# A change to a kernel

A Trainium2 kernel in raw Bass. Each change is traced through the code before it is run; then its result is given, and at the end why.

## The reference

~~~python
import numpy as np
import jax
import jax.numpy as jnp
def _softmax(x, axis=-1):
    return jax.nn.softmax(x, axis=axis)
def _gelu(x):
    return jax.nn.gelu(x, approximate=True)
def _silu(x):
    return jax.nn.silu(x)
def _sigmoid(x):
    return jax.nn.sigmoid(x)
def _layernorm(x, axis=-1, eps=1e-05):
    m = jnp.mean(x, axis=axis, keepdims=True)
    v = jnp.var(x, axis=axis, keepdims=True)
    return (x - m) / jnp.sqrt(v + eps)
def _scatter_add(tgt, idx, src, axis=0):
    return tgt.at[idx].add(src)
def _segment_sum(src, seg, n):
    return jax.ops.segment_sum(src, seg, n)
kernel_name = 'mk_gnn_preln_d1_gnn_r32_4bff94'
def setup_inputs(seed: int=0):
    np.random.seed(seed)
    _w = jnp.asarray
    def _rec_inputs():
        import jax
        import jax.numpy as jnp
        _gk = jax.random.key(seed)
        x = -1.686e-05 + 1 * jax.random.normal(jax.random.fold_in(_gk, 1), (3125, 160), jnp.float32)
        _s = jax.random.randint(jax.random.fold_in(_gk, 2), (25000,), 0, 3125, jnp.int32)
        _d = jax.random.randint(jax.random.fold_in(_gk, 3), (25000,), 0, 3125, jnp.int32)
        _loop = jnp.arange(3125, dtype=jnp.int32)
        src = jnp.concatenate([_s, _d, _loop])
        dst = jnp.concatenate([_d, _s, _loop])
        _o = jnp.argsort(dst, stable=True)
        src = src[_o]
        dst = dst[_o]
        edge_attr_4 = -0.000107899 + 1.00008 * jax.random.normal(jax.random.fold_in(_gk, 11), (53125, 4), jnp.float32)
        edge_attr_8 = jax.random.uniform(jax.random.fold_in(_gk, 12), (53125, 8), jnp.float32, 0.0, 1)
        return (x, src, dst, edge_attr_4, edge_attr_8)
    x, src, dst, edge_attr_4, edge_attr_8 = _rec_inputs()
    def _L0_gnn_setup():
        import jax, jax.numpy as jnp
        import numpy as np
        N = 50000
        E = 25000
        MUL0 = 64
        MUL1 = 32
        NB = 8
        HID = 64
        WNUM = MUL0 + MUL0 + MUL1 + MUL1
        D_IN = MUL0 + 3 * MUL1
        AVG_DEG = E / N
        key = jax.random.key(seed)
        ks = jax.random.split(key, 16)
        p = lambda i, s: jax.random.normal(ks[i], s, jnp.float32)
        return {'node_features': p(0, (N, D_IN)), 'edge_sh': p(1, (E, 4)), 'edge_embed': jax.random.uniform(ks[2], (E, NB), jnp.float32), 'W1_s': p(3, (MUL0, MUL0)), 'W1_v': p(4, (MUL1, MUL1)), 'fc_w1': p(5, (NB, HID)), 'fc_b1': jnp.zeros((HID,), jnp.float32), 'fc_w2': p(6, (HID, WNUM)) * 0.1, 'fc_b2': jnp.zeros((WNUM,), jnp.float32), 'W2_s': p(7, (96, 96)), 'W2_v': p(8, (96, MUL1)), 'Wsc_s': p(9, (MUL0, 96)), 'Wsc_v': p(10, (MUL1, MUL1)), 'edge_index': jax.random.randint(ks[11], (2, E), 0, N)}
    _L0_gnn_all = _L0_gnn_setup()
    _L0_gnn_in = {k: v for k, v in _L0_gnn_all.items() if k in ('W1_s', 'W1_v', 'fc_w1', 'fc_b1', 'fc_w2', 'fc_b2', 'W2_s', 'W2_v', 'Wsc_s', 'Wsc_v')}
    del _L0_gnn_all
    return {'x': x, 'src': src, 'dst': dst, 'edge_attr_4': edge_attr_4, 'edge_attr_8': edge_attr_8, 'L0_gnn_W1_s': _L0_gnn_in['W1_s'], 'L0_gnn_W1_v': _L0_gnn_in['W1_v'], 'L0_gnn_fc_w1': _L0_gnn_in['fc_w1'], 'L0_gnn_fc_b1': _L0_gnn_in['fc_b1'], 'L0_gnn_fc_w2': _L0_gnn_in['fc_w2'], 'L0_gnn_fc_b2': _L0_gnn_in['fc_b2'], 'L0_gnn_W2_s': _L0_gnn_in['W2_s'], 'L0_gnn_W2_v': _L0_gnn_in['W2_v'], 'L0_gnn_Wsc_s': _L0_gnn_in['Wsc_s'], 'L0_gnn_Wsc_v': _L0_gnn_in['Wsc_v']}
def reference(x, src, dst, edge_attr_4, edge_attr_8, L0_gnn_W1_s, L0_gnn_W1_v, L0_gnn_fc_w1, L0_gnn_fc_b1, L0_gnn_fc_w2, L0_gnn_fc_b2, L0_gnn_W2_s, L0_gnn_W2_v, L0_gnn_Wsc_s, L0_gnn_Wsc_v):
    import jax
    import jax.numpy as jnp
    def _L0_gnn_ref(node_features, edge_sh, edge_embed, W1_s, W1_v, fc_w1, fc_b1, fc_w2, fc_b2, W2_s, W2_v, Wsc_s, Wsc_v, edge_index):
        import jax, jax.numpy as jnp
        import numpy as np
        N = 50000
        E = 25000
        MUL0 = 64
        MUL1 = 32
        NB = 8
        HID = 64
        WNUM = MUL0 + MUL0 + MUL1 + MUL1
        D_IN = MUL0 + 3 * MUL1
        AVG_DEG = E / N
        n = node_features.shape[0]
        s = node_features[:, :MUL0]
        v = node_features[:, MUL0:].reshape(n, MUL1, 3)
        xs = s @ W1_s / np.sqrt(MUL0)
        xv = jnp.einsum('nmc,mk->nkc', v, W1_v) / np.sqrt(MUL1)
        src, dst = (edge_index[0], edge_index[1])
        sh0 = edge_sh[:, 0]
        sh1 = edge_sh[:, 1:4]
        w = jax.nn.silu(edge_embed @ fc_w1 + fc_b1) @ fc_w2 + fc_b2
        w_ss = w[:, :MUL0]
        w_sv = w[:, MUL0:2 * MUL0]
        w_vs = w[:, 2 * MUL0:2 * MUL0 + MUL1]
        w_vv = w[:, 2 * MUL0 + MUL1:]
        xs_e = xs[src]
        xv_e = xv[src]
        m0_a = w_ss * xs_e * sh0[:, None]
        m1_a = (w_sv * xs_e)[:, :, None] * sh1[:, None, :]
        m1_b = w_vs[:, :, None] * xv_e * sh0[:, None, None]
        m0_b = w_vv * jnp.einsum('emc,ec->em', xv_e, sh1) / np.sqrt(3.0)
        msg = jnp.concatenate([m0_a, m0_b, m1_a.reshape(-1, MUL0 * 3), m1_b.reshape(-1, MUL1 * 3)], axis=1)
        agg = jax.ops.segment_sum(msg, dst, num_segments=n) / np.sqrt(AVG_DEG)
        agg_s = agg[:, :96]
        agg_v = agg[:, 96:].reshape(n, 96, 3)
        out_s = agg_s @ W2_s / np.sqrt(96.0)
        out_v = jnp.einsum('nmc,mk->nkc', agg_v, W2_v) / np.sqrt(96.0)
        out_s = out_s + s @ Wsc_s / np.sqrt(MUL0)
        out_v = out_v + jnp.einsum('nmc,mk->nkc', v, Wsc_v) / np.sqrt(MUL1)
        scalars = jax.nn.silu(out_s[:, :MUL0])
        gates = jax.nn.silu(out_s[:, MUL0:MUL0 + MUL1])
        gated = out_v * gates[:, :, None]
        feats = jnp.concatenate([scalars, gated.reshape(n, MUL1 * 3)], axis=1)
        return node_features + feats
    edge_index = jnp.stack([src, dst])
    h = jnp.maximum(_layernorm(x, axis=-1), 0.0)
    x = x + _L0_gnn_ref(h, edge_attr_4, edge_attr_8, L0_gnn_W1_s, L0_gnn_W1_v, L0_gnn_fc_w1, L0_gnn_fc_b1, L0_gnn_fc_w2, L0_gnn_fc_b2, L0_gnn_W2_s, L0_gnn_W2_v, L0_gnn_Wsc_s, L0_gnn_Wsc_v, edge_index)
    return x
_drawn_inputs = setup_inputs
def setup_inputs(seed=0):
    import zlib
    import numpy as np
    out = dict(_drawn_inputs(seed))
    spreads = {'L0_gnn_fc_b1': (0.0, 0.1), 'L0_gnn_fc_b2': (0.0, 0.1)}
    factors = {}
    for name, (base, spread) in spreads.items():
        noise = np.random.default_rng([zlib.crc32(name.encode()), seed]).standard_normal(out[name].shape)
        drawn = base * np.exp(spread * noise) if base else spread * noise
        out[name] = jnp.asarray(drawn.astype(out[name].dtype))
    for name, factor in factors.items():
        out[name] = (out[name] * factor).astype(out[name].dtype)
    return out
~~~

## The kernel

This version passes the check below. Parts that the changes do not touch are left out, as marked.

~~~python
from contextlib import ExitStack
import concourse.bass as bass
from concourse import mybir
F32 = mybir.dt.float32
I32 = mybir.dt.int32
ALU = mybir.AluOpType
ACT = mybir.ActivationFunctionType
AX = mybir.AxisListType
N = 3125
E = 53125
D = 160
S0, V0, NC = 64, 32, 3
VD = V0 * NC
NB, HID, WN = 8, 64, 192
TE = 128
QT = 4
NQ = -(-E // (TE * QT))
NT = NQ * QT
EP = NT * TE
SLOTS = 4
NI = NQ // SLOTS
WIN = 12
AC = 4
NTN = 125
NN = N // NTN
WIDE = 112
G = 5
NG = NN // G
LEAD = 3
EPS = 1e-5
DVE_CLEAR = 5120
WARM_NODES = 17
PC = 320
RAW_FROM, RAW_TO = 1, NI - 1
NR = RAW_TO - RAW_FROM
RG = 6
HEAD_RAW = 3
assert NR % RG == 0
NS, ROWS = 6, 32
SLOW_FROM = NI - NS
NA, ACT_ROWS = 3, 18
ACT_FROM = NI - NA
LAST = E - (NT - 1) * TE
FETCHED = [((SLOW_FROM + m) * SLOTS + 1) * QT + QT - 1 for m in range(NS)] + [
# ... lines 45 to 47 left out
def build(nc, x, src_raw, src_t, src_q, dst_t, dst_q, sh_t, emb_t, w1s, w1v, fc1, fb1, fc2, fb2, w2s, w2v, wscs, wscv, out):
    ctx = ExitStack()
    with ctx:
        def sb(name, shape, dt=F32):
            return ctx.enter_context(nc.sbuf_tensor(name, shape, dt))
        def sem(name):
            return ctx.enter_context(nc.semaphore(name))
# ... lines 55 to 75 left out
        M = sb("M", [128, QT, WIN])
        S = sb("S", [128, 2, QT, WIN, 4])
# ... lines 78 to 81 left out
        ps = ctx.enter_context(nc.psum_tensor("ps", [128, 8, 512], F32))
# ... lines 83 to 85 left out
        zero = sb("zero", [128, 1])
        slow = sb("slow", [128, NS + NA + 1, D])
        slow_i = sb("slow_i", [1, len(FETCHED) * TE], I32)
        raw_flat = sb("raw", [128, NR * D])
# ... lines 90 to 94 left out
        table = nc.dram_tensor("table", [N, D], F32, kind="Internal").ap()
        agg_v = agg[:, 0:N * AC].rearrange("p (n c) -> p n c", c=AC)
        xv = x.rearrange("(t p) d -> p t d", p=NTN)
        tablev = table.rearrange("(t p) d -> p t d", p=NTN)
        def vec(ap):
            return ap.rearrange("p (m c) -> p c m", c=NC)
        tmp = ctx.enter_context(ExitStack())
        def sbt(name, shape, dt=F32):
            return tmp.enter_context(nc.sbuf_tensor(name, shape, dt))
# ... lines 104 to 123 left out
        s_raw = [sem(f"s_raw{g}") for g in range(NR // RG)]
        s_slow, s_src, s_rstat, s_rmv, s_rstd2, s_rinv = (sem("s_" + n) for n in ("slow", "src", "rstat", "rmv", "rstd2", "rinv"))
        s_idx, s_dq, s_wn, s_wo, s_oz = (sem("s_" + n) for n in ("idx", "dq", "wn", "wo", "oz"))
        s_pz, s_ident, s_iota, s_zero, s_cact, s_clear = (
# ... lines 128 to 134 left out
        node_loads = [
            (w_s[0:S0, 0:S0], w1s), (w_s[0:S0, S0:], wscs),
            (w_v_in[:, 0, :], w1v.unsqueeze(1).broadcast_to([V0, NC, V0])),
            (w_v_in[:, 1, :], wscv.unsqueeze(1).broadcast_to([V0, NC, V0])),
        ]
        other_loads = [
# ... lines 141 to 146 left out
        TABLE_IN = 32 * len(stores)
        def hT_ps(t):
            return ps[0:VD, t % 4, 0:2 * NTN].rearrange("p (a n) -> p a n", a=2)
        def prod_ps(t):
            return ps[0:NTN, 4 + (t // 2) % 3, 256 * (t % 2):256 * (t % 2) + S0 + 128]
        minb_ps, most_ps = ps[:, 7, 0:NT], ps[0:1, 3, 0:NQ]
        def pair_ps(k):
            return ps[0:NTN, 4 + k % 3, :].rearrange("p (t d) -> p t d", d=256)[:, :, 0:D]
        def node_sp(sp):
            sp.dma_start(raw_i[:, :], src_raw).then_inc(s_rawi, 16)
            for g in range(NG):
                for lo, hi in ((0, WIDE), (WIDE, NTN)):
                    sp.dma_start(x_sb[lo:hi, g * G:g * G + G, :], xv[lo:hi, g * G:g * G + G, :]).then_inc(s_x[g], 16)
            sp.dma_start(src_sb[:, :], src_t).then_inc(s_src, 16)
            sp.dma_start(dq[:, :, :], dst_q).then_inc(s_dq, 16)
            sp.dma_start(dst_sb[:, :], dst_t).then_inc(s_idx, 16)
            for m, t in enumerate(FETCHED):
                sp.dma_start(slow_i[:, m * TE:m * TE + TE], src_q[t:t + 1, :]).then_inc(s_slow, 16)
            sp.dma_start(sh_sb[:, :, :], sh_t).then_inc(s_idx, 16)
            sp.wait_ge(s_oz, 1)
            for dst, w in other_loads:
                sp.dma_start(dst, w).then_inc(s_wo, 16)
            for t0, t1, pairs in stores:
                sp.wait_ge(s_sb, pairs)
                for lo, hi in ((0, WIDE), (WIDE, NTN)):
                    sp.dma_start(tablev[lo:hi, t0:t1, :], prod[lo:hi, t0:t1, :]).then_inc(s_tabw, 16)
            sp.wait_ge(s_spread, 1)
        def node_pool(pool):
            nc.gpsimd.memset(ident[:, :], 0.0).then_inc(s_ident, 1)
            pool.wait_ge(s_ident, 1)
            nc.gpsimd.affine_select(out=ident[:, :], in_=ident[:, :], compare_op=ALU.not_equal, fill=1.0, base=0,
                                    pattern=[[-1, 128]], channel_multiplier=1).then_inc(s_ident, 1)
# ... lines 179 to 183 left out
            nc.gpsimd.memset(dstrel[:, NT:], 0.0)
            nc.gpsimd.memset(slow[:, NS + NA, :], 0.0)
            nc.gpsimd.iota(iota[:, :], pattern=[[1, WIN]], base=0, channel_multiplier=0,
                           allow_small_or_imprecise_dtypes=True).then_inc(s_iota, 1)
            pool.wait_ge(s_rawi, 16)
            for r in range(NR):
                nc.gpsimd.indirect_dma_start(
                    raw[:, r, :], None, x,
                    bass.IndirectOffsetOnAxis(ap=raw_i[:, r:r + 1], axis=0)).then_inc(s_raw[r // RG], 16)
            pool.wait_ge(s_src, 16)
            pool.wait_ge(s_spread, 1)
        def node_act(act):
            for dst, w in node_loads:
                act.dma_start(dst, w).then_inc(s_wn, 16)
            act.wait_ge(s_zero, 2)
            nc.scalar.activation(root[:, :], eps[0:NTN, :], ACT.Sqrt)
            nc.scalar.copy(emb[:, :, :], zero[:, 0:1].unsqueeze(2).broadcast_to([128, SLOTS, 2 * TE]))
            act.wait_ge(s_own, 2)
            act.wait_ge(s_wn, 16 * len(node_loads))
# ... lines 203 to 207 left out
            def h_columns(t):
                act.wait_ge(s_hT, t + 1)
                nc.scalar.activation(hT[:, t, :, :], hT_ps(t), ACT.Relu).then_inc(s_hTsb, 1)
            def products(k):
                t1 = min(2 * k + 2, NN)
                act.wait_ge(s_prod, t1)
                nc.scalar.copy(prod[:, 2 * k:t1, :], pair_ps(k)[:, 0:t1 - 2 * k, :]).then_inc(s_sb, 1)
            def clear(lo, hi):
                nc.scalar.copy(agg[:, lo:hi], zero[:, 0:1].broadcast_to([128, hi - lo])).then_inc(s_cact, 1)
            def std(g):
                act.wait_ge(s_stat, g + 1)
                sl = slice(g * G, g * G + G)
                nc.scalar.activation(rstd[:, sl], meanvar[:, sl, 1], ACT.Sqrt, bias=eps[0:NTN, 0:1]).then_inc(s_std, 1)
            def raw_std(g):
                act.wait_ge(s_rmv, g + 1)
                sl = slice(g * RG, g * RG + RG)
                nc.scalar.activation(raw_rstd[:, sl], raw_mv[:, sl, 1], ACT.Sqrt, bias=eps[:, 0:1]).then_inc(s_rstd2, 1)
# ... lines 225 to 238 left out
        def node_dve(dve):
            chain = [0]
            def link(ins):
                chain[0] += 1
                ins.then_inc(s_dve, 1)
                dve.wait_ge(s_dve, chain[0])
            def tile_stats(g):
                dve.wait_ge(s_x[g], 32)
                for t in range(g * G, g * G + G):
                    nc.vector.bn_stats(stats[:, t, :], x_sb[:, t, :]).then_inc(s_tstat, 1)
            def mean_and_variance(g):
                dve.wait_ge(s_tstat, g * G + G)
                for t in range(g * G, g * G + G):
                    ins = nc.vector.bn_aggr(meanvar[:, t, :], stats[:, t, :])
                ins.then_inc(s_stat, 1)
            def scale_and_bias(g):
                sl = slice(g * G, g * G + G)
                dve.wait_ge(s_std, g + 1)
                link(nc.vector.reciprocal(rstd[:, sl], rstd[:, sl]))
                nc.vector.scalar_tensor_tensor(nmr[:, sl], meanvar[:, sl, 0], -1.0, rstd[:, sl],
                                               ALU.mult, ALU.mult).then_inc(s_rstd, 1)
                dve.wait_ge(s_rstd, g + 1)
            def normalised(g):
                for t in range(g * G, g * G + G):
                    nc.vector.tensor_scalar(z_sb[:, t, :], x_sb[:, t, :], rstd[:, t:t + 1], nmr[:, t:t + 1],
                                            ALU.mult, ALU.add).then_inc(s_z, 1)
            def minima():
                dve.wait_ge(s_dq, 16)
                dve.wait_ge(s_iota, 1)
                nc.vector.tensor_reduce(dmax[:, :], dq[:, :, :], AX.X, ALU.max)
                link(nc.vector.tensor_reduce(dmin[:, :], dq[:, :, :], AX.X, ALU.min))
                link(nc.vector.scalar_tensor_tensor(early[:, :], dmin[:, :], -float(SLOTS),
                                                    qrow[:, :].broadcast_to([NQ, QT]), ALU.mult, ALU.add))
                nc.vector.tensor_tensor(spread[:, :], dmax[:, :], dmin[:, :], ALU.subtract)
                link(nc.vector.tensor_scalar(early[:, :], early[:, :], float(NTN * (SLOTS * (LEAD - 1) - 2)), float(WIN),
                                             ALU.is_gt, ALU.mult))
                link(nc.vector.tensor_tensor(spread[:, :], spread[:, :], early[:, :], ALU.add))
                nc.vector.tensor_tensor(diag[:, :, :], dmin[:, :].unsqueeze(1).broadcast_to([NQ, NQ, QT]),
                                        ident[0:NQ, 0:NQ].unsqueeze(2).broadcast_to([NQ, NQ, QT]), ALU.mult)
                nc.vector.tensor_reduce(most[:, :], spread[:, :], AX.X, ALU.max).then_inc(s_mm, 1)
            def output_weights():
                dve.wait_ge(s_wo, 16 * len(other_loads))
                dve.wait_ge(s_wn, 16 * len(node_loads))
                nc.vector.tensor_tensor(w_own[:, :, :], w_v_in[:, 1, :].unsqueeze(1).broadcast_to([VD, NC, V0]),
                                        own_c[:, :].unsqueeze(2).broadcast_to([VD, NC, V0]), ALU.mult)
                for ap, k in ((wo_v[:, :], c), (wo_s[0:96, :], c), (wo_s[96:128, :], c * 3.0 ** -0.5)):
                    nc.vector.tensor_scalar_mul(ap, ap, k)
            def raw_moments(g):
                dve.wait_ge(s_raw[g], 16 * RG)
                for r in range(g * RG, g * RG + RG):
                    nc.vector.bn_stats(raw_stats[:, r, :], raw[:, r, :]).then_inc(s_rstat, 1)
                dve.wait_ge(s_rstat, g * RG + RG)
                for r in range(g * RG, g * RG + RG):
                    ins = nc.vector.bn_aggr(raw_mv[:, r, :], raw_stats[:, r, :])
                ins.then_inc(s_rmv, 1)
            def raw_scale(g):
                sl = slice(g * RG, g * RG + RG)
                dve.wait_ge(s_rstd2, g + 1)
                nc.vector.reciprocal(raw_rstd[:, sl], raw_rstd[:, sl])
                nc.vector.tensor_copy(raw_mean[:, sl], raw_mv[:, sl, 0]).then_inc(s_rinv, 1)
            def windows():
                dve.wait_ge(s_idx, 32)
                dve.wait_ge(s_minb, 1)
                nc.vector.scalar_tensor_tensor(dstrel[:, 0:NT], dst_sb[:, :], float(WIN), minb_ps,
                                               ALU.add, ALU.subtract)
                nc.vector.tensor_scalar_add(base[:, :], minb_ps[0:1, :], -float(WIN)).then_inc(s_base, 1)
            def passes_needed():
                dve.wait_ge(s_row, 1)
                link(nc.vector.tensor_reduce(widest[:, :], most_ps, AX.X, ALU.max))
                nc.vector.tensor_scalar_add(widest_i[:, :], widest[:, :], 1.0).then_inc(s_spread, 1)
                dve.wait_ge(s_base, 1)
                dve.wait_ge(s_spread, 1)
            nc.vector.memset(zero[:, :], 0.0).then_inc(s_zero, 1)
            nc.vector.memset(eps[:, :], EPS).then_inc(s_zero, 1)
            nc.vector.memset(ps[64:96, 0:4, 0:2 * NTN], 0.0)
            nc.vector.memset(ps[64:96, 0, 2 * TE:3 * TE], 0.0).then_inc(s_pz, 1)
            nc.vector.memset(ones[:, :], 1.0).then_inc(s_ones, 1)
            nc.vector.memset(w_s[S0:VD, :], 0.0)
            b, c = V0 ** -0.5, (2.0 / 96.0) ** 0.5
            nc.vector.memset(w_tab[:, V0 * NC:], 0.0).then_inc(s_own, 1)
            dve.wait_ge(s_ident, 2)
            link(nc.vector.tensor_reduce(own_c[:, :], ident[0:VD, 0:VD].rearrange("p (m c) -> p c m", c=NC),
                                         AX.X, ALU.add))
            nc.vector.tensor_scalar_mul(own_c[:, :], own_c[:, :], b).then_inc(s_own, 1)
            tile_stats(0)
            mean_and_variance(0)
            for g in range(NG):
                if g + 1 < NG:
                    tile_stats(g + 1)
                    mean_and_variance(g + 1)
                scale_and_bias(g)
                normalised(g)
            minima()
            raw_moments(0)
            windows()
            passes_needed()
            output_weights()
            for g in range(1, HEAD_RAW):
                raw_moments(g)
            nc.vector.memset(agg[:, 0:DVE_CLEAR], 0.0).then_inc(s_clear, 1)
            for g in range(HEAD_RAW):
                raw_scale(g)
            dve.wait_ge(s_rinv, HEAD_RAW)
            dve.wait_ge(s_clear, 1)
            dve.wait_ge(s_iota, 2)
            dve.wait_ge(s_cact, 1)
        def node_pe(pe):
            pe.wait_ge(s_ident, 2)
            for _ in range(WARM_NODES):
                nc.tensor.matmul(ps[:, 7, 0:128], ident[:, :], ident[:, :], start=True, stop=True)
            pe.wait_ge(s_pz, 1)
            for t in range(NN + 2):
                if t < NN:
                    pe.wait_ge(s_z, t + 1)
                    if t >= 4:
                        pe.wait_ge(s_hTsb, t - 3)
                    nc.tensor.transpose(hT_ps(t)[0:S0, 0, :], z_sb[:, t, 0:S0], ident[0:NTN, 0:NTN])
                    nc.tensor.transpose(hT_ps(t)[:, 1, :], z_sb[:, t, S0:D],
                                        ident[0:NTN, 0:NTN]).then_inc(s_hT, 1)
                if t >= 2:
                    u = t - 2
                    if u == 0:
                        pe.wait_ge(s_scaled, 1)
                    pe.wait_ge(s_hTsb, u + 1)
                    if u >= 6:
                        pe.wait_ge(s_sb, u // 2 - 2)
                    nc.tensor.matmul(prod_ps(u)[:, 0:128], hT[:, u, 0, :], w_s[:, 0:128], start=True, stop=True)
                    nc.tensor.matmul(prod_ps(u)[:, S0:S0 + 128], hT[:, u, 1, :], w_tab[:, :],
                                     start=True, stop=True).then_inc(s_prod, 1)
            pe.wait_ge(s_ones, 1)
            pe.wait_ge(s_mm, 1)
            nc.tensor.matmul(minb_ps, ones[:, :], diag.rearrange("p q t -> p (q t)"),
                             start=True, stop=True).then_inc(s_minb, 1)
            nc.tensor.transpose(most_ps, most[:, :], ident[0:NQ, 0:NQ]).then_inc(s_row, 1)
            pe.wait_ge(s_hTsb, NN)
            pe.wait_ge(s_sb, (NN + 1) // 2)
            pe.wait_ge(s_wo, 16 * len(other_loads))
            pe.wait_ge(s_spread, 1)
        tmp.close()
        gath = sb("gath", [128, SLOTS, QT, D])
        P = sb("P", [128, 2, QT, PC])
        hr = sb("hr", [128, D])
        hrT = sb("hrT", [VD, 2, TE])
        aggT = sb("aggT", [128, AC, NTN])
        hTt = sb("hTt", [VD, 2, NTN])
        gates = [sb(f"gates{k}", [NTN, V0]) for k in range(3)]
        xh = [sb(f"xh{k}", [NTN, D]) for k in range(3)]
        res = [sb(f"res{k}", [NTN, D]) for k in range(3)]
        p_emb = [sem(f"p_emb{h}") for h in range(SLOTS // 2)]
        p_gath = [sem(f"p_gath{u}") for u in range(SLOTS)]
        p_last = [sem(f"p_last{j}") for j in range(QT)]
        p_slow = [sem(f"p_slow{m}") for m in range(len(FETCHED))]
        p_hidps, p_hid, p_w, p_prod, p_S, p_out, p_agg, p_win = (
            sem("p_" + n) for n in ("hidps", "hid", "w", "prod", "S", "out", "agg", "win"))
        p_rstat, p_rmv, p_rstd, p_rinv, p_rsub, p_rh = (
            sem("p_" + n) for n in ("rstat", "rmv", "rstd", "rinv", "rsub", "rh"))
        p_prime, p_seed, p_M = (sem("p_" + n) for n in ("prime", "seed", "M"))
        n_cols, n_ps, n_act, n_xh, n_xlast, n_gate, n_res, n_out = (
            sem("n_" + n) for n in ("cols", "ps", "act", "xh", "xlast", "gate", "res", "out"))
        pass_sems = p_emb + p_gath + p_last + p_slow + [p_rstat, p_rmv, p_rstd, p_rinv, p_rsub, p_rh, p_prime, p_seed, p_M, p_hidps, p_hid, p_w, p_prod, p_S, p_out, p_agg, p_win,
                                      n_cols, n_ps, n_act, n_xh, n_xlast, n_gate, n_res, n_out]
        def hid_ps(u):
            return ps[:, u % 2, 0:2 * TE]
        rawT_ps = ps[0:VD, 0, 2 * TE:4 * TE].rearrange("p (a n) -> p a n", a=2)
        raw_ps = ps[:, 0, 2 * TE:2 * TE + D]
        def landed(i, u):
            whole = (i + 1) * (16 * QT)
            if u == 1 and isinstance(i, int) and i >= SLOW_FROM:
                return whole - 16 * (i - SLOW_FROM + 1)
            if u == 2 and isinstance(i, int) and i >= ACT_FROM:
                return whole - 16 * (i - ACT_FROM + 1)
            if u < SLOTS - 1 or isinstance(i, int) and i < RAW_FROM:
                return whole
            return i * (16 * QT - 16) + 16 * (QT + RAW_FROM - 1)
        def w_ps(u):
            return ps[:, 2 + 2 * (u % 2):4 + 2 * (u % 2), :].rearrange("p b (j w) -> p (b j) w", j=2)
        def out_ps(u):
            return ps[:, 6 + u % 2, 0:QT * WIN * AC].rearrange("p (j n c) -> p j n c", j=QT, c=AC)
        def last_ps(j):
            lo = WIN * AC * (j % 2) * (j < 2)
            return ps[:, (2, 2, 3, 7)[j], lo:lo + WIN * AC].rearrange("p (n c) -> p n c", c=AC)
        o_ps = [ps[0:NTN, 7, 2 * TE:2 * TE + WN], ps[0:NTN, 1, 0:WN], ps[0:NTN, 0, 0:WN]]
        def of(t):
            return 0 if not isinstance(t, int) or t < NN - 2 else t - (NN - 3)
        node_sp(nc.sync)
        node_pool(nc.gpsimd)
        node_act(nc.scalar)
        node_dve(nc.vector)
        node_pe(nc.tensor)
        end = nc.values_load(widest_i[0:1, 0:1], min_val=1, max_val=N + WIN,
                             skip_runtime_bounds_check_because="dst lies in [0, N)")
        def passes():
            with nc.Block() as block:
                @block.sync
                def _(sp):
                    def embeddings(i, u):
                        q = i * SLOTS + u
                        if i > 0:
                            sp.wait_ge(p_hidps, q - SLOTS + 2)
                        sp.dma_start(emb[0:2 * NB, u:u + 2, :], emb_t[:, q * 2 * TE:(q + 2) * 2 * TE].rearrange(
                            "p (u e) -> p u e", u=2)).then_inc(p_emb[u // 2], 16)
                    def store(t):
                        sp.wait_ge(n_res, t + 1)
                        sp.dma_start(out[bass.ds(t * NTN, NTN), :], res[of(t)][:, :]).then_inc(n_out, 16)
                    def fetch(m, p, r):
                        sp.dma_start(slow[p:p + 1, m, :], table[bass.ds(r, 1), :]).then_inc(p_slow[m], 16)
                    def indices(n0, n1):
                        return nc.values_load_multi_w_load_instructions(
                            slow_i[0:1, n0:n1], engines=[mybir.EngineType.SP], min_val=0, max_val=N - 1,
                            skip_runtime_bounds_check_because="src lies in [0, N)")[1]
                    for i in range(NI):
                        n0 = ROWS * (i - 1)
                        n1 = min(n0 + ROWS, NS * TE)
                        for u in range(SLOTS):
                            if u % 2 == 0:
                                embeddings(i, u)
                            if i == 1 and u == 0:
                                sp.wait_ge(s_slow, 16 * len(FETCHED))
                                sp.wait_ge(s_tabw, TABLE_IN)
                            if 0 <= n0 < n1:
                                if u == 0:
                                    idx = indices(n0, n1)
                                for n in range(n0 + ROWS * u // SLOTS, min(n0 + ROWS * (u + 1) // SLOTS, n1)):
                                    fetch(n // TE, n % TE, idx[n - n0])
                            if i == NI - 2 and u == 0:
                                m = NS + NA
                                for p, r in enumerate(indices(m * TE, m * TE + LAST)):
                                    fetch(m, p, r)
                            if i > LEAD and u == SLOTS - 1:
                                store(i - LEAD - 1)
                    store(NN - 3)
                    store(NN - 2)
                    sp.wait_ge(n_res, NN)
                    sp.dma_start(out[N - NTN:N - NTN + WIDE, :], res[2][0:WIDE, :]).then_inc(n_out, 16)
                    sp.wait_ge(n_out, 16 * NN + 16)
                @block.gpsimd
                def _(pool):
                    pool.wait_ge(s_tabw, TABLE_IN)
                    for q in range(NQ):
                        u = q % SLOTS
                        if q >= SLOTS and q % 2 == 0:
                            pool.wait_ge(p_prod, q - SLOTS + 2)
                            pool.wait_ge(p_w, q - 1)
                        raw_tile = u == SLOTS - 1 and q // SLOTS >= RAW_FROM
                        slow_tile = u == 1 and q // SLOTS >= SLOW_FROM or u == 2 and q // SLOTS >= ACT_FROM
                        for j in range(QT - raw_tile - slow_tile):
                            t = q * QT + j
                            arrived = p_gath[u] if q < NQ - 1 else p_last[j]
                            nc.gpsimd.indirect_dma_start(
                                gath[:, u, j, :], None, table,
                                bass.IndirectOffsetOnAxis(ap=src_sb[:, t:t + 1], axis=0)).then_inc(arrived, 16)
                    for u in range(SLOTS):
                        pool.wait_ge(p_gath[u], landed(NI - 1 - u // (SLOTS - 1), u))
                    for j in range(QT - 1):
                        pool.wait_ge(p_last[j], 16)
                @block.scalar
                def _(act):
                    def node_columns(t, added):
                        act.wait_ge(p_agg, added)
                        if not (isinstance(t, int) and t == 0):
                            act.wait_ge(n_ps, t)
                        nc.scalar.copy(aggT[:, :, :], agg[:, bass.ds(t * (NTN * AC), NTN * AC)].rearrange(
                            "p (n c) -> p c n", c=AC))
                        nc.scalar.copy(hTt.rearrange("p a n -> p (a n)"),
                                       hT_flat[:, bass.ds(t * (2 * NTN), 2 * NTN)]).then_inc(n_cols, 1)
                    def node_tile(t):
                        k = of(t)
                        act.wait_ge(n_ps, t + 1)
                        if not (isinstance(t, int) and (t == 0 or k)):
                            act.wait_ge(n_out, t * 16)
                        nc.scalar.activation(gates[k][:, :], o_ps[k][:, S0:96], ACT.Silu)
                        nc.scalar.activation(res[k][:, 0:S0], o_ps[k][:, 0:S0], ACT.Silu).then_inc(n_act, 1)
                    def step(i, u, tile=None):
                        q = i * SLOTS + u
                        act.wait_ge(p_hidps, q + 1)
                        if not (isinstance(i, int) and q < 2):
                            act.wait_ge(p_w, q - 1)
                        ins = nc.scalar.activation(hid[:, u % 2, :, :].rearrange("p g e -> p (g e)"), hid_ps(u), ACT.Silu,
                                                   bias=fb1_sb[:, 0:1])
                        if i >= SLOW_FROM and u == 0:
                            act.wait_ge(p_slow[i - SLOW_FROM], 16 * TE)
                            act.wait_ge(p_prod, q - 2)
                            ins = nc.scalar.copy(gath[:, 1, QT - 1, :], slow[:, i - SLOW_FROM, :])
                        if i >= ACT_FROM and u == 1:
                            act.wait_ge(p_slow[NS + i - ACT_FROM], 16 * TE)
                            act.wait_ge(p_prod, q - 2)
                            ins = nc.scalar.copy(gath[:, 2, QT - 1, :], slow[:, NS + i - ACT_FROM, :])
                        if i >= RAW_TO and u == 2:
                            act.wait_ge(p_slow[NS + NA], 16 * LAST)
                            act.wait_ge(p_prod, q - 2)
                            ins = nc.scalar.copy(gath[:, SLOTS - 1, QT - 1, :], slow[:, NS + NA, :])
                        with_raw = RAW_FROM <= i < RAW_TO
                        if with_raw and u == 0:
                            ins = nc.scalar.copy(hrT[:, :, :], rawT_ps)
                        if with_raw and u == 2:
                            act.wait_ge(p_prod, q - 2)
                            ins = nc.scalar.copy(gath[:, SLOTS - 1, QT - 1, :], raw_ps)
                        ins.then_inc(p_hid, 1)
                        if isinstance(i, int) and i == 0 and u < 2:
                            act.wait_ge(p_prime, 2 * u + 2)
                        else:
                            act.wait_ge(p_prod, q - 1)
                        nc.scalar.copy(w_ps(u)[:, :, 0:WN],
                                       fb2_sb[:, :].unsqueeze(1).broadcast_to([128, QT, WN])).then_inc(p_seed, 1)
                        if tile is not None and u == 0:
                            node_columns(tile, q * QT - 2 * QT)
                        if tile is not None and u == 1:
                            node_tile(tile)
                        if 1 <= i:
                            fetch_rows(i, u)
                    rows = []
                    def fetch_rows(i, u):
                        n0 = ACT_ROWS * (i - 1)
                        n1 = min(n0 + ACT_ROWS, NA * TE)
                        if n0 >= n1:
                            return
                        if u == 0:
                            if i == 1:
                                act.wait_ge(s_slow, 16 * len(FETCHED))
                                act.wait_ge(s_tabw, TABLE_IN)
                            rows[:] = nc.values_load_multi_w_load_instructions(
                                slow_i[0:1, NS * TE + n0:NS * TE + n1], engines=[mybir.EngineType.Activation], min_val=0,
                                max_val=N - 1, skip_runtime_bounds_check_because="src lies in [0, N)")[1]
                        for n in range(n0 + ACT_ROWS * u // SLOTS, min(n0 + ACT_ROWS * (u + 1) // SLOTS, n1)):
                            m, p = NS + n // TE, n % TE
                            act.dma_start(slow[p:p + 1, m, :], table[bass.ds(rows[n - n0], 1), :]).then_inc(p_slow[m], 16)
                    def raw_std(g):
                        act.wait_ge(p_rmv, g - HEAD_RAW + 1)
                        sl = slice(g * RG, g * RG + RG)
                        nc.scalar.activation(raw_rstd[:, sl], raw_mv[:, sl, 1], ACT.Sqrt,
                                             bias=eps[:, 0:1]).then_inc(p_rstd, 1)
                    for i in range(LEAD + 1):
                        for u in range(SLOTS):
                            step(i, u, i - LEAD if i >= LEAD else None)
                        if i == 1:
                            for g in range(HEAD_RAW, NR // RG):
                                raw_std(g)
                    for i in range(LEAD + 1, NI):
                        for u in range(SLOTS):
                            step(i, u, i - LEAD)
                    node_columns(NN - 2, (NQ - 2) * QT)
                    node_tile(NN - 2)
                    node_tile(NN - 1)
                    act.wait_ge(n_res, NN)
                    act.dma_start(out[N - NTN + WIDE:N, :], res[2][WIDE:NTN, :]).then_inc(n_out, 16)
                @block.vector
                def _(dve):
                    nc.vector.tensor_scalar_add(dstrel[:, 0:NT], dstrel[:, 0:NT], -float(WIN))
                    nc.vector.tensor_scalar(base[:, :], base[:, :], float(WIN), float(N - 1),
                                            ALU.add, ALU.min).then_inc(p_win, 1)
                    dve.wait_ge(p_win, 1)
                    nc.vector.tensor_scalar_mul(base_i[:, :], base[:, :], float(AC)).then_inc(p_win, 1)
                    dve.wait_ge(p_win, 2)
                    def matches(q):
                        t = q * QT
                        if not (isinstance(q, int) and q == 0):
                            dve.wait_ge(p_S, q)
                        nc.vector.tensor_tensor(M[:, :, :], iota[:, :].unsqueeze(1).broadcast_to([128, QT, WIN]),
                                                dstrel[:, bass.ds(t, QT)].unsqueeze(2).broadcast_to([128, QT, WIN]),
                                                ALU.is_equal).then_inc(p_M, 1)
                    def selectors(q, u):
                        dve.wait_ge(p_M, q + 1)
                        nc.vector.tensor_tensor(
                            S[:, u % 2, :, :, :], M[:, :, :].unsqueeze(3).broadcast_to([128, QT, WIN, 4]),
                            sh_sb[:, bass.ds(q * QT, QT), :].unsqueeze(2).broadcast_to([128, QT, WIN, 4]),
                            ALU.mult).then_inc(p_S, 1)
                    def products(i, q, u):
                        dve.wait_ge(p_gath[u], landed(i, u))
                        dve.wait_ge(p_w, q + 1)
                        w, g, pu = w_ps(u), gath[:, u, :, :], P[:, u % 2, :, :]
                        nc.vector.tensor_tensor(pu[:, :, 0:128].rearrange("p j (a m) -> p j a m", a=2),
                                                w[:, :, 0:128].rearrange("p j (a m) -> p j a m", a=2),
                                                g[:, :, 0:S0].unsqueeze(2).broadcast_to([128, QT, 2, S0]), ALU.mult)
                        for a in range(2):
                            lo = 128 + V0 * a
                            ins = nc.vector.tensor_tensor(
                                pu[:, :, 128:PC].rearrange("p j (c a m) -> p j c a m", c=NC, a=2)[:, :, :, a, :],
                                w[:, :, lo:lo + V0].unsqueeze(2).broadcast_to([128, QT, NC, V0]),
                                g[:, :, S0:D].rearrange("p j (c m) -> p j c m", c=NC), ALU.mult)
                        ins.then_inc(p_prod, 1)
                    def last_products(j):
                        u = SLOTS - 1
                        if j < QT - 1:
                            dve.wait_ge(p_last[j], 16)
                        dve.wait_ge(p_w, NQ)
                        w, g, pj = w_ps(u)[:, j, :], gath[:, u, j, :], P[:, u % 2, j, :]
                        nc.vector.tensor_tensor(
                            pj[:, 0:128].rearrange("p (a m) -> p a m", a=2),
                            w[:, 0:128].rearrange("p (a m) -> p a m", a=2),
                            g[:, 0:S0].unsqueeze(1).broadcast_to([128, 2, S0]), ALU.mult)
                        nc.vector.tensor_tensor(
                            pj[:, 128:PC].rearrange("p (c a m) -> p c a m", c=NC, a=2),
                            w[:, 128:WN].rearrange("p (a m) -> p a m", a=2).unsqueeze(1).broadcast_to([128, NC, 2, V0]),
                            g[:, S0:D].rearrange("p (c m) -> p c m", c=NC).unsqueeze(2).broadcast_to([128, NC, 2, V0]),
                            ALU.mult).then_inc(p_prod, 1)
                    def columns(q):
                        return nc.values_load_multi_w_load_instructions(
                            base_i[0:1, bass.ds(q * QT, QT)], engines=[mybir.EngineType.DVE], min_val=0,
                            max_val=(N - 1) * AC, skip_runtime_bounds_check_because="base is clamped to [0, N)")[1]
                    def add_windows(q, u, cols, more=True, tile=None):
                        dve.wait_ge(p_out, q + 1)
                        for j in range(QT):
                            if more and j == 0:
                                matches(q + 2)
                            if more and j == 1:
                                selectors(q + 2, u)
                            if tile is not None and j == 0:
                                dve.wait_ge(n_act, tile + 1)
                            if not (isinstance(q, int) and q == 0 and j == 0):
                                dve.wait_ge(p_agg, q * QT + j)
                            a = agg[:, bass.ds(cols[j], WIN * AC)]
                            nc.vector.tensor_tensor(a, out_ps(u)[:, j, :, :].rearrange("p n c -> p (n c)"), a,
                                                    ALU.add).then_inc(p_agg, 1)
                    def last_add(j, col):
                        dve.wait_ge(p_out, NQ + max(j, 1))
                        dve.wait_ge(p_agg, NT - QT + j)
                        a = agg[:, bass.ds(col, WIN * AC)]
                        nc.vector.tensor_tensor(a, last_ps(j).rearrange("p n c -> p (n c)"), a, ALU.add).then_inc(p_agg, 1)
                    def with_input(t):
                        if not (isinstance(t, int) and (t == 0 or of(t))):
                            dve.wait_ge(n_res, t)
                        nc.vector.scalar_tensor_tensor(xh[of(t)][:, :], z_flat[:, bass.ds(t * D, D)], 0.0,
                                                       x_flat[:, bass.ds(t * D, D)], ALU.max, ALU.add).then_inc(
                                                           n_xlast if of(t) else n_xh, 1)
                    def gated(t):
                        dve.wait_ge(n_act, t + 1)
                        g = gates[of(t)][:, :].unsqueeze(1).broadcast_to([NTN, NC, V0])
                        v = o_ps[of(t)][:, 96:192].rearrange("p (c m) -> p c m", c=NC)
                        nc.vector.tensor_tensor(vec(res[of(t)][:, S0:D]), v, g, ALU.mult).then_inc(n_gate, 1)
                    def residual(t):
                        if of(t):
                            dve.wait_ge(n_xlast, of(t))
                        else:
                            dve.wait_ge(n_xh, t + 1)
                        dve.wait_ge(n_gate, t + 1)
                        r = res[of(t)][:, :]
                        nc.vector.tensor_tensor(r, r, xh[of(t)][:, :], ALU.add).then_inc(n_res, 1)
                    def raw_moments(g):
                        dve.wait_ge(s_raw[g], 16 * RG)
                        for r in range(g * RG, g * RG + RG):
                            nc.vector.bn_stats(raw_stats[:, r, :], raw[:, r, :]).then_inc(p_rstat, 1)
                        dve.wait_ge(p_rstat, (g - HEAD_RAW + 1) * RG)
                        for r in range(g * RG, g * RG + RG):
                            ins = nc.vector.bn_aggr(raw_mv[:, r, :], raw_stats[:, r, :])
                        ins.then_inc(p_rmv, 1)
                    def raw_scale(g):
                        sl = slice(g * RG, g * RG + RG)
                        dve.wait_ge(p_rstd, g - HEAD_RAW + 1)
                        nc.vector.reciprocal(raw_rstd[:, sl], raw_rstd[:, sl])
                        nc.vector.tensor_copy(raw_mean[:, sl], raw_mv[:, sl, 0]).then_inc(p_rinv, 1)
                        dve.wait_ge(p_rinv, g - HEAD_RAW + 1)
                    def raw_rows(i):
                        r = i - RAW_FROM
                        nc.vector.tensor_tensor(hr[:, :], raw_flat[:, bass.ds(r * D, D)],
                                                raw_mean[:, bass.ds(r, 1)].broadcast_to([128, D]),
                                                ALU.subtract).then_inc(p_rsub, 1)
                        dve.wait_ge(p_rsub, r + 1)
                        nc.vector.scalar_tensor_tensor(hr[:, :], hr[:, :], 0.0,
                                                       raw_rstd[:, bass.ds(r, 1)].broadcast_to([128, D]),
                                                       ALU.max, ALU.mult).then_inc(p_rh, 1)
                    def step(i, u, tile=None):
# ... lines 700 to 756 left out
                def _(pe):
                    def prime(bank):
                        nc.tensor.matmul(ps[:, bank, 0:256 + WN], x_flat[:, 0:128], x_flat[:, 0:256 + WN],
                                         start=True, stop=True).then_inc(p_prime, 1)
# ... lines 761 to 775 left out
                    def weights(q, u):
                        pe.wait_ge(p_hid, q + 1)
                        pe.wait_ge(p_seed, q + 1)
                        for g in range(2):
                            ins = nc.tensor.matmul(w_ps(u)[:, 2 * g:2 * g + 2, 0:WN], hid[:, u % 2, g, :], fc2_sb[:, :, :],
                                                   start=False, stop=True, skip_group_check=True)
                        ins.then_inc(p_w, 1)
                    def scatter_tile(pj, sj, oj):
                        nc.tensor.matmul(oj[0:64, :, 0:3], pj[:, 64:128], sj[:, :, 1:4], start=True, stop=True)
                        nc.tensor.matmul(oj[0:64, :, 3], pj[:, 0:64], sj[:, :, 0], start=True, stop=True)
                        for c in range(NC):
                            lo = 128 + 64 * c
                            ins = nc.tensor.matmul(oj[64:128, :, c:4:3 - c], pj[:, lo:lo + 64], sj[:, :, 0:2 + c:1 + c],
                                                   start=(c == 0), stop=(c == NC - 1), skip_group_check=True)
                        return ins
                    def scatter(q, u):
                        pe.wait_ge(p_prod, q + 1)
                        pe.wait_ge(p_S, q + 1)
                        if not (isinstance(q, int) and q < 2):
                            pe.wait_ge(p_agg, (q - 1) * QT)
                        for j in range(QT):
                            ins = scatter_tile(P[:, u % 2, j, :], S[:, u % 2, j, :, :], out_ps(u)[:, j, :, :])
                        ins.then_inc(p_out, 1)
                    def last_scatter(j):
                        u = SLOTS - 1
                        pe.wait_ge(p_prod, NQ + j)
                        if j == 0:
                            pe.wait_ge(p_S, NQ)
                        if j == 3:
                            pe.wait_ge(p_agg, NT - 2 * QT)
                        scatter_tile(P[:, u % 2, j, :], S[:, u % 2, j, :, :], last_ps(j)).then_inc(p_out, 1)
                    def own_part(o, h0, h1):
                        nc.tensor.matmul(o[:, 0:96], h0, w_s[:, S0:], start=True, stop=False, skip_group_check=True)
                        nc.tensor.matmul(o[:, 96:192], h1, w_own.rearrange("p c k -> p (c k)"),
                                         start=False, stop=False, skip_group_check=True)
                    def sums_part(o, sums):
                        nc.tensor.matmul(o[:, 0:96], sums[3], wo_s[:, :], start=False, stop=False, skip_group_check=True)
                        for k in range(NC):
                            ins = nc.tensor.matmul(o[:, 96 + V0 * k:96 + V0 * (k + 1)], sums[k][0:VD, :], wo_v[:, :],
                                                   start=False, stop=(k == NC - 1), skip_group_check=True)
                        ins.then_inc(n_ps, 1)
                    def node_tile(t):
                        pe.wait_ge(n_cols, t + 1)
                        if not (isinstance(t, int) and t == 0):
                            pe.wait_ge(n_gate, t)
                        own_part(o_ps[of(t)], hTt[:, 0, :], hTt[:, 1, :])
                        sums_part(o_ps[of(t)], [aggT[:, k, :] for k in range(AC)])
# ... lines 823 to 867 left out
def kernel(**inputs):
# ... lines 869 to 896 left out
    aps = [nc.dram_tensor(k, v.shape, mybir.dt.from_np(v.dtype), kind="ExternalInput").ap() for k, v in arrays.items()]
    o = nc.dram_tensor("out", (N, D), F32, kind="ExternalOutput").ap()
# ... lines 899 to 902 left out
~~~

## The check

Each version is built for the chip and then run in the instruction-level simulator with its race detector on. The run must end, and the outputs must be finite and agree with the reference within bounds. A version can fail by a data race, a semaphore race, a deadlock, NaN or inf, wrong values, a read of memory that it has not written, or a refusal by the build. The simulator fills memory that was never written with NaN and refuses most reads of bytes that still belong to an earlier tile.

## Change 1, to the kernel above

~~~diff
--- before.py
+++ after.py
@@ -441,7 +441,7 @@
                         sp.wait_ge(n_res, t + 1)
                         sp.dma_start(out[bass.ds(t * NTN, NTN), :], res[of(t)][:, :]).then_inc(n_out, 16)
                     def fetch(m, p, r):
-                        sp.dma_start(slow[p:p + 1, m, :], table[bass.ds(r, 1), :]).then_inc(p_slow[m], 16)
+                        sp.dma_start(slow[p:p + 1, m, :].bitcast(mybir.dt.uint8), table.rearrange("n d -> (n d)").bitcast(mybir.dt.uint8)[bass.ds(r, 4 * D)].unsqueeze(0)).then_inc(p_slow[m], 16)
                     def indices(n0, n1):
                         return nc.values_load_multi_w_load_instructions(
                             slow_i[0:1, n0:n1], engines=[mybir.EngineType.SP], min_val=0, max_val=N - 1,
~~~

### Trace

1. The diff has one hunk, in `fetch(m, p, r)` of the sync block. The destination `slow[p:p + 1, m, :]` becomes a uint8 view. The source `table[bass.ds(r, 1), :]` becomes a flattened uint8 view of `table`, sliced by `bass.ds(r, 4 * D)`. The semaphore `p_slow[m]`, its increment of 16, the buffers and the callers stay.

2. Sizes first. D = 160, so `slow[p:p + 1, m, :]` holds 160 fp32 = 640 bytes, shape [1, 640] as uint8. The flattened table has 3125 * 160 = 500000 fp32 = 2000000 bytes. The slice gives [640] and `unsqueeze(0)` gives [1, 640]. The two shapes agree, and both dtypes are uint8, so no cast is asked of a sync-queue DMA. The Trainium skill (DMA: Bandwidth & Descriptors) ties only casts, accumulation and the like to GpSimd. Does a one-byte operand break alignment? The SBUF page lets a 1-byte dtype start anywhere. No refusal follows from that.

3. Which unit has `r`? `indices` loads from `slow_i` with `max_val=N - 1`, filled from `src_q[t:t + 1, :]`. The scalar queue reads its own part of the same `slow_i` and uses `table[bass.ds(rows[n - n0], 1), :]`, so entries are row numbers 0..3124. The old sync line used `r` on the row axis. In the new view the axis counts bytes, while `r` is not multiplied by 640. The copy takes bytes r .. r+639 where row r lies at 640r .. 640r+639.

4. Numbers. r = 0 gives the right row. r = 1 reads bytes 1..640, where row 1 is 640..1279. A middle r = 1500 reads 1500..2139, that is parts of rows 2 and 3, where row 1500 starts at byte 960000. The last, r = 3124, reads 3124..3763, parts of rows 4 and 5. Is any of it out of bounds or unwritten? 3763 is far below 2000000, and the rows were stored: the block waits `sp.wait_ge(s_tabw, TABLE_IN)` at i == 1, u == 0, with `TABLE_IN = 32 * len(stores)`, before the first fetch. That wait closes the ordering with the stores too.

5. Trips. NQ = 104, NI = 26, SLOW_FROM = 20. At i = 1, n0 = 0 and n1 = 32, so rows 0..31 of m = 0 go out, eight per u. At i = 12, n runs 352..383, m = 2. At i = 24, n0 = 736 and n1 = 768, the last of m = 5. At i = 24, u = 0 the five LAST rows go to m = NS + NA = 9. Each slot m < 6 gets 128 DMAs, so `act.wait_ge(p_slow[i - SLOW_FROM], 16 * TE)` is still met with 2048; slot 9 reaches 80 = 16 * LAST. No deadlock, and the destinations stay disjoint partitions.

6. What do the bytes hold? For r a multiple of 4 the result is finite values from other rows. For r % 4 = 1 each assembled fp32 takes bytes 1, 2, 3 of one table float and byte 0 of the next. Little-endian, the new top byte is a low mantissa byte, close to uniform, and the next byte is the old sign/high exponent. Exponent 255 needs seven ones in the low bits of the top byte (1 in 128) and the old sign bit set (about half): roughly 1 in 256. For r % 4 = 2 or 3 the exponent bits likewise come from mantissa bytes, about 1 in 256. Can zeros prevent this? The table holds products of Relu columns with dense weights, so its mantissas are full.

7. About three quarters of 773 fetched rows are misaligned: near 580 rows of 160 values, with hundreds of NaN or inf patterns expected. Several distinct offsets and about six source rows are reused, but the offsets cover thousands of byte positions, so all-finite is not credible. Other values reach magnitudes near 1e38.

8. Where do they go? At i = 20, u = 0, `nc.scalar.copy(gath[:, 1, QT - 1, :], slow[:, i - SLOW_FROM, :])` moves them. `products` multiplies them by w into P, and `scatter_tile` contracts P over 128 edges with S. An entry of S that is 0 does not hide a NaN or inf: 0 times it is NaN, so it spreads over the window. `add_windows` adds it into `agg`, and the output matmuls read `agg`. A non-finite result reaches `out`.

9. The remaining engines: the scalar fetches for slots 6..8 still index rows. The queue neighbours of the changed DMA, `embeddings` and `store`, keep their waits. Parts of `step` and `kernel` are left out; nothing printed rescales `slow_i`.

10. Ranking: the unscaled byte offset is certain on every schedule. Wrong rows alone would give wrong values, but the misaligned floats carry exponent 255 and meet the finite check first. The forecast is NaN or inf.

Verdict before the run: it produces NaN or inf (chance of passing: 2 in 100).

### Result

The version produced NaN or inf.

~~~text
NonfiniteError: slow has 82 nan elements, 0.40039062499999994%
~~~

## Trying a fix

Step 3 found it: row number `r` used as a byte offset. The message's 82 of 0.4004% are 20480 = 128 * 160 values, one slot of `slow`, caught before step 8's spread. The repair must supply the 640-byte row pitch; a row axis on the byte view does.

~~~diff
--- before.py
+++ after.py
@@ -442,5 +442,5 @@
                         sp.dma_start(out[bass.ds(t * NTN, NTN), :], res[of(t)][:, :]).then_inc(n_out, 16)
                     def fetch(m, p, r):
-                        sp.dma_start(slow[p:p + 1, m, :].bitcast(mybir.dt.uint8), table.rearrange("n d -> (n d)").bitcast(mybir.dt.uint8)[bass.ds(r, 4 * D)].unsqueeze(0)).then_inc(p_slow[m], 16)
+                        sp.dma_start(slow[p:p + 1, m, :].bitcast(mybir.dt.uint8), table.rearrange("n d -> (n d)").bitcast(mybir.dt.uint8).rearrange("(n b) -> n b", b=4 * D)[bass.ds(r, 1), :]).then_inc(p_slow[m], 16)
                     def indices(n0, n1):
                         return nc.values_load_multi_w_load_instructions(
~~~

Row r now starts at byte 640r, and the last one, 3124, ends at 2000000, the end of the view. Both sides stay [1, 640] uint8; counts and waits are unchanged. The small risk left is the lowering of a register-held row on the reshaped byte view, but the original line also scaled a register-held row. A pass is likely. Chance of passing: 92 in 100.

The patched version passed the check.

The pass confirms that a row axis of 640 bytes on the flat uint8 view cures the fault; the patched version was not run on a chip. The patch adds no wait and gives up only the flat one-axis slice with its `unsqueeze(0)`; the byte-typed copy from the flattened `table` stays. No other printed place needs mending, since the scalar queue's `table[bass.ds(rows[n - n0], 1), :]` already slices rows.

## Why change 1 failed

The deciding rule is that a slice's index counts units of the axis that it slices; it comes from the code. Before the change, `table[bass.ds(r, 1), :]` was protected by its row axis, whose step supplied the row pitch. A chip would be harmed too: the bytes are the wrong ones whatever the checker does. Chip run: not run.

The trace in hindsight. The forecast was right. Step 3 decided it, and step 6 turned the wrong offset into exponent 255. Recounted: 773 fetched rows (6 * 128 + 5), about 580 misaligned, NI = 26, 2048 and 80 for the waits, and the byte ranges of step 4 all hold. Step 6's full mantissas were an estimate from the table's contents, and the result bears it out. Step 8 follows the values on to `out`; the message shows the check stopping earlier, at `slow`. Step 9 rested in part on left-out lines of `step` and `kernel`; the patched version passed with those lines unchanged.

To carry over. When an operand is re-viewed in another dtype or flattened and then sliced, check that the index counts units of the new axis; a misaligned byte offset into fp32 data can give NaN, not just another row.
